# A change to a kernel

A Trainium2 kernel in raw Bass. Each change is traced through the code before it is run; then its result is given, and at the end why.

## The inputs

From the reference program:

~~~python
kernel_name = 'mk_conv_seq_d4_conv_nchw128_e1eb27'
~~~

The reference program's inputs, by name, type and shape:

~~~text
x: float32 [4, 128, 64, 64]
L0_conv_q_w: float32 [128, 128]
L0_conv_q_b: float32 [128]
L0_conv_v_w: float32 [128, 128]
L0_conv_v_b: float32 [128]
L0_conv_lw1_w: float32 [32, 128]
L0_conv_lw1_b: float32 [32]
L0_conv_lw2_w: float32 [1, 32]
L0_conv_lw2_b: float32 [1]
L0_conv_bw1_w: float32 [32, 128]
L0_conv_bw1_b: float32 [32]
L0_conv_bw2_w: float32 [1, 32]
L0_conv_bw2_b: float32 [1]
L0_conv_lin_w: float32 [128, 128, 3, 3]
L0_conv_lin_b: float32 [128]
L1_conv_W_in: float32 [128, 256]
L1_conv_K_conv: float32 [128, 1, 3, 3]
L1_conv_b_conv: float32 [128]
L1_conv_gamma: float32 [128]
L1_conv_beta: float32 [128]
L1_conv_W_dt: float32 [128, 136]
L1_conv_b_dt: float32 [136]
L1_conv_W_dtr: float32 [8, 128]
L1_conv_b_dtr: float32 [128]
L1_conv_A_log: float32 [128, 64]
L1_conv_D_param: float32 [128]
L1_conv_W_out: float32 [128, 128]
L2_conv_Wf: float32 [1, 128]
L2_conv_bf: float32 [1]
L2_conv_Wg: float32 [1, 128]
L2_conv_bg: float32 [1]
L2_conv_Wh: float32 [128, 128]
L2_conv_bh: float32 [128]
L3_conv_Win: float32 [512, 128]
L3_conv_conv_w: float32 [256, 1, 4]
L3_conv_conv_b: float32 [256]
L3_conv_Wx: float32 [40, 256]
L3_conv_Wdt: float32 [256, 8]
L3_conv_bdt: float32 [256]
L3_conv_A_log: float32 [256, 16]
L3_conv_D: float32 [256]
L3_conv_Wout: float32 [128, 256]
L3_conv_gn_w: float32 [128]
L3_conv_gn_b: float32 [128]
~~~

## The kernel

This version passes the check below. Parts that the changes do not touch are left out, as marked.

~~~python
from contextlib import ExitStack
import itertools
import numpy as _np
import concourse.bass as bass
from concourse import mybir
F32 = mybir.dt.float32
BF16 = mybir.dt.bfloat16
ALU = mybir.AluOpType
ACT = mybir.ActivationFunctionType
AX = mybir.AxisListType
B, C, H, W = 4, 128, 64, 64
N = H * W
T = N // 128
BANK = 512
NB = N // BANK
ds = bass.ds
def columns(widths):
    at, out = 0, {}
# ... lines 19 to 26 left out
def sparse_attention_layer(nc, x, w, weights_in, first_in, rest_in):
    CH = 1024
    NC = N // CH
# ... lines 30 to 38 left out
    with ctx:
        sb = lambda name, shape, dt=F32: ctx.enter_context(nc.sbuf_tensor("l0_" + name, shape, dt))
        sem = lambda name: ctx.enter_context(nc.semaphore("l0_" + name))
        wt = lambda name: w[:, L0_AT[name]]
# ... lines 43 to 67 left out
        ps = ctx.enter_context(nc.psum_tensor("l0_ps", [128, 8, BANK], F32))
# ... lines 69 to 93 left out
        def _(pe):
# ... lines 95 to 100 left out
            with pe.Fori(0, B) as b:
# ... lines 102 to 113 left out
                for j in range(NB // 2):
                    pe.wait_ge(v_out, b * NB + j + 1)
                    for p in range(2):
                        at = (2 * j + p) * BANK
# ... lines 118 to 127 left out
                for t in range(T):
                    p, at = t // 4 % 2, t // 8 * BANK + t % 4 * 128
# ... lines 130 to 147 left out
                def step(new, old, older, h):
# ... lines 149 to 158 left out
                    def transpose(g):
# ... lines 160 to 162 left out
                        for j in range(4):
                            at = (4 * g + j) * 128
# ... lines 165 to 194 left out
                for j in range(NB):
                    for tap in range(9):
                        dy, dx = tap // 3, tap % 3
                        at = L0_AT["lin_w"].start + tap * C
# ... lines 199 to 269 left out
        def _(dve):
# ... lines 271 to 278 left out
            with dve.Fori(0, B) as b:
# ... lines 280 to 282 left out
                for j in range(NB):
                    dve.wait_ge(v_mm, b * NB + j + 1)
                    nc.vector.tensor_tensor(vT[:, j * BANK:(j + 1) * BANK].rearrange("p (a c) -> p a c", a=4),
                                            ps[:, j, :].rearrange("p (a c) -> p a c", a=4),
                                            wt("v_b").unsqueeze(1).broadcast_to([128, 4, 128]),
                                            ALU.add).then_inc(v_out, 1)
# ... lines 289 to 368 left out
                for j in range(NB):
# ... lines 370 to 374 left out
                    nc.vector.tensor_tensor(part, part, lin[:, j % 2, :], ALU.add).then_inc(residual_done, 1)
# ... lines 376 to 378 left out
S1 = 64
R1 = 8
# ... lines 381 to 393 stand in the diff
    NC = N // CH
    NCH = B * NC
    PAIRS = S1 // 2
# ... lines 397 to 400 left out
    with ctx:
        sb = lambda name, shape, dt=F32: ctx.enter_context(nc.sbuf_tensor("l1_" + name, shape, dt))
        sem = lambda name: ctx.enter_context(nc.semaphore("l1_" + name))
        wt = lambda name: w[:, L1_AT[name]]
        ident = wt("ident")
        half = lambda j: slice(j * BANK, (j + 1) * BANK)
        taps = sb("taps", [128, 9, C])
# ... lines 408 to 415 left out
        du = sb("du", [128, 2, CH])
        duT = sb("duT", [128, 2, BLK, 128])
# ... lines 418 to 424 stand in the diff
        z3, rows_sb = usq, z1[0:S1, :]
        part = z2[0:PARTS * SEL, 0:CH // 2].bitcast(BF16)
# ... lines 427 to 432 left out
        conv_raw = xt[:].rearrange("p s n -> p (s n)")[:, 0:10 * C]
        ps = ctx.enter_context(nc.psum_tensor("l1_ps", [128, 8, BANK], F32))
        flat = lambda a: ps[:, a:a + 2, :].rearrange("p a b -> p (a b)")
        even_in, odd_in, y_sum = flat(0), flat(2), flat(4)
# ... lines 437 to 449 left out
        conv_mm = sem("conv_mm"); silu_out = sem("silu_out"); g_out = sem("g_out")
        b_mm = sem("b_mm"); inp_done = sem("inp_done"); xt_ready = sem("xt_ready"); xt_mm = sem("xt_mm")
        xt_made = sem("xt_made")
# ... lines 453 to 459 stand in the diff
                engine.wait_ge(signal, count)
        def window(unit):
            K, q = divmod(unit, S1)
            n = q // HS if K % 2 else 2 * USES - 1 - q // HS
            first = 4 * (n // 2) + n % 2 + (1 if K % 2 else 2)
            return slice(first, first + CH)
# ... lines 466 to 468 left out
        def along(K):
            return slice(None, None, -1) if K % 2 else slice(None)
        def turned_before(P):
            return P // PAIRS * len(TURNED) + sum(k < P % PAIRS for k in TURNED)
# ... lines 473 to 506 left out
        def _(pe):
# ... lines 508 to 537 left out
            def prep_c(K, p, j):
# ... lines 539 to 542 left out
                nc.tensor.matmul(prep_ps[0:S1, :], wt("c_w"), u[:, p, half(j)], start=True, stop=True).then_inc(bc_mm, 1)
# ... lines 544 to 570 left out
            def convolution(K, j, n):
                if n == 0:
                    at_least(pe, g_out, 2 * K + j)
                b, c = divmod(K, NC)
# ... lines 575 to 579 left out
                c0, c1 = max(0, -dx), min(W, W - dx)
                ins = nc.tensor.matmul(out[:, r0 - first:r1 - first, c0:c1], taps[:, 3 * (dy + 1) + dx + 1, :],
                                       xs[:, r0 + dy:r1 + dy, c0 + dx:c1 + dx], start=n == 0, stop=n == 8)
                if n == 8:
                    ins.then_inc(conv_mm, 1)
            def project(K, j):
                pe.wait_ge(yg_ready, K + 1)
                if j:
                    pe.wait_ge(residual_done, 2 * K + 1)
                elif K + 2 < NCH:
# ... lines 590 to 594 left out
                nc.tensor.matmul(prep_ps, wt("out_w"), yg[:, half(j)], start=True, stop=True).then_inc(out_mm, 1)
# ... lines 596 to 604 left out
            def turn_back(P, odd):
                n = halves_before(P, odd)
                at_least(pe, scan_done, 2 * P + odd - 1)
                by_pool = odd and P % PAIRS in MADE
# ... lines 609 to 616 left out
                    ins.then_inc(xt_mm, 1)
            def add_pair(P, phase):
# ... lines 619 to 631 stand in the diff
                if phase == 1:
                    ins.then_inc(sum_mm, 2)
# ... lines 634 to 654 left out
            for K in range(NCH):
                p = K % 2
                for k in range(PAIRS):
# ... lines 658 to 661 left out
                    if K + 1 < NCH:
# ... lines 663 to 675 left out
                            prep_delta(K + 1, k - 16)
                        if k in (25, 27):
                            prep_duT(K + 1, 1 - p, (k - 25) // 2)
                    if k in (21, 22) and K:
                        project(K - 1, k - 21)
                    if P > 1:
                        add_pair(P - 2, 0)
                    if k + 1 in TURNED:
                        turn_back(P + 1, 0)
                    elif P + 1 < NCH * PAIRS:
# ... lines 686 to 692 left out
                project(NCH - 1, j)
        @block.scalar
# ... lines 695 to 702 stand in the diff
                nc.scalar.activation(root[:], var[:], ACT.Ln)
                act.drain()
                nc.scalar.activation(root[:], root[:], ACT.Exp, scale=-0.5).then_inc(root_ready, 1)
            def add_beta(K, p, j):
                act.wait_ge(u_scaled, 2 * K + j + 1)
                part_u = u[:, p, half(j)]
                nc.scalar.activation(part_u, part_u, ACT.Identity, bias=wt("beta")).then_inc(u_ready, 1)
            def bdt_copy(K, j):
# ... lines 711 to 714 left out
                nc.scalar.activation(rest[:, half(j)], prep_ps[0:DT_AT + R1, :], ACT.Identity,
# ... lines 716 to 731 left out
            def delta_copy(K, p, j):
# ... lines 733 to 736 left out
                nc.scalar.activation(delta[:, p, half(j)], prep_ps, ACT.Relu,
                                     bias=wt("dtr_b")).then_inc(delta_out, 1)
# ... lines 739 to 752 left out
            def silu(K, j):
# ... lines 754 to 756 left out
                nc.scalar.activation(cg[:, half(j)], conv_ps, ACT.Silu, bias=wt("conv_b")).then_inc(silu_out, 1)
                nc.scalar.preload_act_table_set("natural_log_exp_and_others")
            def decays(unit, p):
# ... lines 760 to 765 left out
                nc.scalar.activation(decay[:, unit % DS, :], crossed[:] if q % 2 else delta[:, p, :], ACT.Exp,
                                     scale=wt("A")[:, q:q + 1]).then_inc(decay_ready, 1)
            def turned_input(P, odd, p):
# ... lines 769 to 773 left out
                at = k if odd else SEL + TURNED.index(k)
# ... lines 775 to 785 left out
            nc.scalar.activation(wt("A"), wt("A"), ACT.Exp).then_inc(A_ready, 1)
# ... lines 787 to 850 left out
        def _(pool):
# ... lines 852 to 872 left out
            def soft_max(K, p):
                pool.wait_ge(exp_ln, 3 * K + 3)
                nc.gpsimd.tensor_tensor(delta[:, p, :], delta[:, p, :], z2[:], ALU.add).then_inc(low_ready, 1)
# ... lines 876 to 878 left out
            def soft_sum(K, p):
                pool.wait_ge(low_ready, 2 * K + 2)
                nc.gpsimd.tensor_tensor(delta[:, p, :], delta[:, p, :], z3[:], ALU.add).then_inc(delta_ready, 1)
            def input_rate(K, p):
# ... lines 883 to 892 stand in the diff
                pool.wait_ge(c_in[unit % CS], 16 * (unit // CS) + 16)
                nc.gpsimd.tensor_tensor(hc[:, unit % CS, :], h[:, unit % HS, window(unit)][:, along(K)], hc[:, unit % CS, :],
                                        ALU.mult).then_inc(hc_done, 1)
            def odd_input(P, p):
                K, k = divmod(P, PAIRS)
                if k == MADE[0]:
# ... lines 899 to 914 left out
            if 0 in MADE:
                odd_input(0, 0)
            for K in range(NCH):
                p = K % 2
                for k in range(PAIRS):
                    P = K * PAIRS + k
                    if P + 1 < NCH * PAIRS and (k + 1) % PAIRS in MADE:
                        odd_input(P + 1, p if k + 1 < PAIRS else 1 - p)
                    if K + 1 < NCH and k == 7:
# ... lines 924 to 931 stand in the diff
                        if k == 14:
                            split_rest(K + 1)
# ... lines 934 to 939 left out
                        if k == 22:
# ... lines 941 to 947 stand in the diff
                dve.wait_ge(var_mm, K + 1)
                nc.vector.tensor_scalar(var[:], prep_ps[:, 0:BLK], 1.0 / C, 1e-5, ALU.mult, ALU.add).then_inc(var_rstd, 1)
            def scale_u(K, p, j):
                dve.wait_ge(rstd_mm, 2 * K + j + 1)
                part_u = u[:, p, half(j)]
                nc.vector.scalar_tensor_tensor(out=part_u, in0=part_u, scalar=wt("gamma"), in1=prep_ps, op0=ALU.mult,
                                               op1=ALU.mult).then_inc(u_scaled, 1)
            def bt_copy(K, p):
                dve.wait_ge(bt_mm, K + 1)
                nc.vector.tensor_tensor(BT[:, p, :, :], prep_ps[:, 0:BLK * BTW].rearrange("p (t n) -> p t n", t=BLK),
                                        wt("bt_b").unsqueeze(1).broadcast_to([128, BLK, BTW]),
                                        ALU.add).then_inc(bt_ready, 1)
            def gate_conv(K, j):
                dve.wait_ge(silu_out, 2 * K + j + 1)
# ... lines 962 to 972 stand in the diff
                nc.vector.tensor_tensor(own, own, prep_ps, ALU.add).then_inc(residual_done, 1)
# ... lines 974 to 978 left out
            def scan(P, odd):
                unit = 2 * P + odd
                K, q = divmod(unit, S1)
                if odd or P % PAIRS in TURNED:
# ... lines 983 to 987 left out
                at = last_column(unit - S1) if K % NC else 0
                before = h[:, unit % HS, at:at + 1] if K % NC else zero[:]
                nc.vector.tensor_tensor_scan(h[:, unit % HS, window(unit)][:, along(K)], decay[:, unit % DS, :],
                                             odd_in if odd else even_in, before, ALU.mult, ALU.add).then_inc(scan_done, 1)
# ... lines 992 to 999 left out
            nc.vector.tensor_scalar(wt("A"), wt("A"), -1.0, None, ALU.mult).then_inc(setup, 1)
# ... lines 1001 to 1004 left out
            nc.vector.tensor_tensor(taps[:], conv_raw[:, C:].rearrange("p (t c) -> p t c", c=C),
                                    conv_raw[:, 0:C].unsqueeze(1).broadcast_to([128, 9, C]), ALU.mult).then_inc(taps_ready, 1)
            bt_copy(0, 0)
            even_input(0, 0)
            for K in range(NCH):
                p = K % 2
                for k in range(PAIRS):
                    P = K * PAIRS + k
# ... lines 1013 to 1022 stand in the diff
                    if k in (21, 22) and K:
                        residual(K - 1, k - 21)
                    if K + 1 < NCH:
                        if k == 5:
                            rstds(K + 1)
                        if k in (8, 9):
# ... lines 1029 to 1036 stand in the diff
L2_AT, L2_WIDTH = columns(L2_WEIGHTS)
def rank_one_attention_layer(nc, x, w, weights_in, x_dram):
    BANK_ORDER = [*range(1, NB), 0]
    ctx = ExitStack()
    with ctx:
        sb = lambda name, shape, dt=F32: ctx.enter_context(nc.sbuf_tensor("l2_" + name, shape, dt))
        sem = lambda name: ctx.enter_context(nc.semaphore("l2_" + name))
        wt = lambda name: w[:, L2_AT[name]]
# ... lines 1045 to 1048 left out
        hs = sb("hs", [128, 2, C])
# ... lines 1050 to 1058 left out
        ps = ctx.enter_context(nc.psum_tensor("l2_ps", [128, 8, BANK], F32))
        xb_ready = sem("xb_ready"); bank_free = sem("bank_free")
        g_mm = sem("g_mm"); g_out = sem("g_out"); f_mm = sem("f_mm"); f_out = sem("f_out")
        h_mm = sem("h_mm"); h_out = sem("h_out"); max_ready = sem("max_ready")
        exp_ready = sem("exp_ready"); hs_ready = sem("hs_ready"); tile_mm = sem("tile_mm"); sum_mm = sem("sum_mm")
# ... lines 1064 to 1066 left out
        def _(sp):
            for b in range(B):
                for j in range(0, NB, 2):
                    sp.wait_ge(bank_free, NB + b * NB + j + 2)
                    at = slice(b * N + j * BANK, b * N + (j + 2) * BANK)
                    sp.dma_start(x_dram[:, at], x[:, at]).then_inc(x_stored, 16)
            sp.wait_ge(x_stored, 16 * B * NB // 2)
        @block.tensor
        def _(pe):
            pe.sem_inc(tile_mm, 2)
            pe.wait_ge(weights_in, 16)
            with pe.Fori(0, B) as b:
# ... lines 1079 to 1089 left out
                for n, j in enumerate(BANK_ORDER):
                    pe.wait_ge(g_out, b * NB + n + 1)
# ... lines 1092 to 1097 left out
                def tile(t, s, start=False, stop=False):
                    pe.wait_ge(hs_ready, b * T + t + 1)
                    for j in range(NB):
                        ins = nc.tensor.matmul(ps[:, j, :], hs[:, s, :], E[:, s, j * BANK:(j + 1) * BANK], start=start,
                                               stop=stop)
                        if stop:
                            ins.then_inc(sum_mm, 1)
# ... lines 1105 to 1111 left out
                pe.wait_ge(sum_mm, b * NB + NB)
                pe.sem_inc(tile_mm, 1)
        @block.scalar
        def _(act):
            act.wait_ge(weights_in, 16)
            with act.Fori(0, B) as b:
                for n, j in enumerate(BANK_ORDER):
                    act.wait_ge(g_mm, b * NB + n + 1)
                    nc.scalar.activation(g[:, j * BANK:(j + 1) * BANK], ps[:, j, :], ACT.Identity,
                                         bias=wt("g_b")).then_inc(g_out, 1)
# ... lines 1122 to 1129 left out
        def _(dve):
            dve.sem_inc(bank_free, NB)
            dve.wait_ge(weights_in, 16)
            with dve.Fori(0, B) as b:
                nc.vector.tensor_copy(xb[:], x[:, ds(b * N, N)]).then_inc(xb_ready, 1)
                for n, j in enumerate(BANK_ORDER):
                    if j == 0:
                        dve.wait_ge(f_mm, b + 1)
                        nc.vector.tensor_scalar(f[:], ps[:, 0, 0:T], wt("f_b"), None, ALU.add).then_inc(f_out, 1)
                    dve.wait_ge(g_out, b * NB + n + 1)
# ... lines 1140 to 1152 left out
                for n, j in enumerate(BANK_ORDER):
                    dve.wait_ge(h_mm, b * NB + n + 1)
                    nc.vector.tensor_tensor(hT[:, j * BANK:(j + 1) * BANK].rearrange("p (a c) -> p a c", a=4),
                                            ps[:, j, :].rearrange("p (a c) -> p a c", a=4),
                                            wt("h_b").unsqueeze(1).broadcast_to([128, 4, C]), ALU.add).then_inc(h_out, 1)
# ... lines 1158 to 1164 left out
                for j in range(NB):
                    dve.wait_ge(sum_mm, b * NB + j + 1)
                    part = x[:, ds(b * N + j * BANK, BANK)]
                    nc.vector.tensor_tensor(part, part, ps[:, j, :], ALU.add).then_inc(bank_free, 1)
                dve.drain()
DI = 256
TI = DI // 128
S3 = 16
R3 = 8
K3 = 4
PAD = K3 - 1
GROUP = 32
ODD_AT = S3 // 2
C_AT = S3
# ... lines 1179 to 1185 stand in the diff
    L = B * N
    CH = 1024
    NCH = L // CH
    NK = 2 * NCH
    NS = NK * TI
    PAIRS = S3 // 2
    BLK = CH // 128
    HS, DS, CS, XS = 4, 4, 8, 4
    USES = TI * S3 // HS
    ctx = ExitStack()
    with ctx:
        sb = lambda name, shape, dt=F32: ctx.enter_context(nc.sbuf_tensor("l3_" + name, shape, dt))
        sem = lambda name: ctx.enter_context(nc.semaphore("l3_" + name))
# ... lines 1199 to 1201 left out
        wt = lambda name: w[:, L3_AT[name]]
        ident = wt("ident")
        col = lambda name, i, n=1: w[:, L3_AT[name].start + i:L3_AT[name].start + i + n]
        half = lambda j: slice(j * BANK, (j + 1) * BANK)
# ... lines 1206 to 1208 left out
        slots = lambda at, n: ring[:, at * CH:(at + n) * CH].rearrange("p (s n) -> p s n", s=n)
# ... lines 1210 to 1213 left out
        gate = sb("gate", [128, TI, CH])
# ... lines 1215 to 1217 left out
        duT = sb("duT", [128, 2, BLK, 128])
        BT = sb("BT", [128, 2, BLK, S3])
# ... lines 1220 to 1226 stand in the diff
        recon = sb("recon", [128, CH])
        loaded = sb("loaded", [128, CH])
# ... lines 1229 to 1231 left out
        ps = ctx.enter_context(nc.psum_tensor("l3_ps", [128, 8, BANK], F32))
        flat = lambda a: ps[:, a:a + 2, :].rearrange("p a b -> p (a b)")
        even_in, odd_in, y_sum = flat(0), flat(2), flat(4)
# ... lines 1235 to 1238 left out
        u_mm = sem("u_mm"); u_raw = sem("u_raw"); gate_raw = sem("gate_raw"); u_out = sem("u_out"); z_mm = sem("z_mm"); gate_out = sem("gate_out")
        gate_stored = sem("gate_stored"); gate_loaded = sem("gate_loaded")
# ... lines 1241 to 1245 left out
        b_mm = sem("b_mm"); inp_done = sem("inp_done"); xt_ready = sem("xt_ready"); xt_made = sem("xt_made"); xt_mm = sem("xt_mm")
        decay_ready = sem("decay_ready"); scan_done = sem("scan_done")
# ... lines 1248 to 1254 stand in the diff
            if count > 0:
                engine.wait_ge(signal, count)
        def place(K):
            d, c = divmod(K, NCH)
            return (NCH - 1 - c) * CH if d else c * CH
        forward = lambda K: K < NCH
        in_time = lambda K: forward(K) == (K % 2 == 0)
        def turned(P):
            return P % PAIRS in TURNED3[forward(P // PAIRS // TI)]
        def made(P):
            return P % PAIRS in MADE3[forward(P // PAIRS // TI)]
        turned_before = [0, *itertools.accumulate(int(turned(P)) for P in range(NS * PAIRS))]
        made_before = [0, *itertools.accumulate(int(made(P)) for P in range(NS * PAIRS))]
# ... lines 1268 to 1281 left out
        with nc.Block() as block:
            @block.sync
            def _(sp):
                def load_x(K):
# ... lines 1286 to 1289 left out
                    at = place(K)
# ... lines 1291 to 1293 left out
                def store_rows(K):
                    sp.wait_ge(rest_out, 2 * K + 2)
                    sp.dma_start(rows_dram[K * S3:(K + 1) * S3, :], rest[C_AT:C_AT + S3, :]).then_inc(rows_stored, 16)
# ... lines 1297 to 1310 left out
                def store_gate(S):
                    K, e = divmod(S, TI)
                    sp.wait_ge(gate_out, 2 * S + 2)
                    sp.dma_start(gate_dram[:, e * L + place(K):e * L + place(K) + CH], gate[:, e, :])\
                        .then_inc(gate_stored, 16)
                def load_gate(S):
                    K, e = divmod(S, TI)
                    sp.wait_ge(gated_ready, S - 1)
                    sp.wait_ge(gate_stored, 16 * NCH * TI)
                    at_least(sp, gate_loaded, 16 * (S - NCH * TI))
                    sp.dma_start(gate[:, e, :], gate_dram[:, e * L + place(K):e * L + place(K) + CH])\
                        .then_inc(gate_loaded, 16)
# ... lines 1323 to 1358 left out
            def _(pe):
                def conv(n, some):
# ... lines 1361 to 1365 left out
                    for k in some:
                        at = j * BANK + (k if forward(K) else PAD - k)
# ... lines 1368 to 1371 left out
                def project_z(S, j):
                    K, e = divmod(S, TI)
                    at = PAD + j * BANK
# ... lines 1375 to 1388 left out
                def project_delta(T, j):
                    e = T % TI
                    nc.tensor.matmul([V, U][j], w[DT_AT:DT_AT + R3, L3_AT["dtr_w"].start + e * 128:L3_AT["dtr_w"].start + (e + 1) * 128],
                                     rest[DT_AT:DT_AT + R3, half(j)], start=True, stop=True).then_inc(delta_mm, 1)
                def turn_du(T, j):
                    pe.wait_ge(du_ready, T + 1)
                    for t in range(4):
                        at = j * BANK + t * 128
                        ins = nc.tensor.transpose([V, U][j][:, t * 128:(t + 1) * 128], du[:, T % 2, at:at + 128], ident)
                    ins.then_inc(duT_mm, 1)
                def project_out(K, j):
                    pe.wait_ge(gated_ready, 2 * K + 2)
# ... lines 1401 to 1426 left out
                        ins.then_inc(xt_mm, 1)
                def add_pair(P, phase):
# ... lines 1429 to 1441 stand in the diff
                    if phase == 1:
                        ins.then_inc(sum_mm, 2)
                    else:
                        ins.then_inc(first_half_mm, 1)
                def pieces(S, r):
                    K, e = divmod(S, TI)
                    n = 2 * S + 6
                    more = S + 1 < NS
                    if r == 0 and more:
                        pe.wait_ge(duT_out, 2 * S + 2)
                        if e == 1:
                            pe.wait_ge(rest_out, 2 * K + 4)
                        elif K > 1:
# ... lines 1455 to 1464 left out
                    if r == 2 and forward(K):
# ... lines 1466 to 1479 left out
                    if r == 5:
                        if forward(K):
                            pe.wait_ge(gate_out, 2 * S + 2)
# ... lines 1483 to 1533 left out
                for P in (NS * PAIRS - 2, NS * PAIRS - 1):
# ... lines 1535 to 1539 left out
            @block.scalar
            def _(act):
# ... lines 1542 to 1548 stand in the diff
                    at_least(act, gated_ready, S - 1)
                    at_least(act, gate_stored, 16 * (S - 1))
                    nc.scalar.activation(gate[:, S % TI, half(j)], [V, U][j], ACT.Identity).then_inc(gate_raw, 1)
                def silu_raw(S, n):
                    K, e, j = n // 4, n // 2 % 2, n % 2
                    own = u[:, K % 2, e, half(j)]
                    act.wait_ge(u_raw, S + 1)
                    nc.scalar.activation(own, own, ACT.Silu).then_inc(u_out, 1)
                    own = gate[:, S % TI, half(0)]
                    act.wait_ge(gate_raw, S + 1)
                    nc.scalar.activation(own, own, ACT.Silu).then_inc(gate_out, 1)
# ... lines 1560 to 1566 stand in the diff
                    act.wait_ge(z_mm, 2 * S + j + 1)
                    at_least(act, gated_ready, S - 1)
                    at_least(act, gate_stored, 16 * (S - 1))
                    nc.scalar.activation(gate[:, e, half(j)], [V, U][j], ACT.Silu).then_inc(gate_out, 1)
                def exp_set():
                    nc.scalar.preload_act_table_set("natural_log_exp_and_others")
                def rest_copy(K, j):
# ... lines 1574 to 1578 left out
                    nc.scalar.activation(rest[:, half(j)], [U, V][j], ACT.Copy).then_inc(rest_out, 1)
                def split_high(K):
                    act.wait_ge(rest_out, 2 * K + 2)
                    nc.scalar.activation(part[:], rest[0:PARTS * SEL, :], ACT.Identity,
                                         scale=col("below_top", 0)[0:PARTS * SEL, :]).then_inc(part_ready, 1)
                def split_middle(K):
                    act.wait_ge(rest_ready, K + 1)
                    nc.scalar.activation(part[:], rest[0:PARTS * SEL, :], ACT.Identity,
                                         scale=col("below_top", 1)[0:PARTS * SEL, :]).then_inc(part_ready, 1)
                def delta_copy(T, j):
# ... lines 1589 to 1592 left out
                    nc.scalar.activation(delta[:, T % 2, half(j)], [V, U][j], ACT.Relu,
                                         bias=col("dtr_b", T % TI)).then_inc(delta_out, 1)
# ... lines 1595 to 1607 left out
                def result_copy(K, j):
                    act.wait_ge(out_mm, 2 * K + j + 1)
                    at_least(act, recon_stored, 16 * K)
                    nc.scalar.activation(recon[:, half(j)], [U, V][j], ACT.Copy).then_inc(recon_ready, 1)
                def decays(unit):
# ... lines 1613 to 1618 left out
                    nc.scalar.activation(decay[:, unit % DS, :], (crossed if q % 2 else delta)[:, S % 2, :], ACT.Exp,
                                         scale=col("A", S % TI * S3 + q)).then_inc(decay_ready, 1)
                def turned_input(P, odd):
# ... lines 1622 to 1626 left out
                    n, at = halves_before(P, odd), odd * (S3 // 2) + r
# ... lines 1628 to 1672 left out
                nc.scalar.activation(wt("A"), wt("A"), ACT.Exp).then_inc(A_ready, 1)
# ... lines 1674 to 1703 left out
            def _(pool):
# ... lines 1705 to 1717 left out
                def soft_max(T):
                    pool.wait_ge(exp_ln, 3 * T + 3)
                    nc.gpsimd.tensor_tensor(delta[:, T % 2, :], delta[:, T % 2, :], z2[:], ALU.add).then_inc(max_ready, 1)
                def soft_sum(T):
                    pool.wait_ge(max_ready, T + 1)
                    pool.wait_ge(low_ready, T + 1)
                    nc.gpsimd.tensor_tensor(delta[:, T % 2, :], delta[:, T % 2, :], z3[:], ALU.add).then_inc(delta_ready, 1)
                def input_rate(T):
                    K, e = divmod(T, TI)
                    pool.wait_ge(delta_ready, T + 1)
# ... lines 1728 to 1741 stand in the diff
                    pool.wait_ge(duT_out, 2 * S + 2)
                    pool.wait_ge(bt_ready, K + 1)
# ... lines 1744 to 1746 left out
                    at = S3 // 2 + r
                    nc.gpsimd.tensor_tensor(into, duT[:, S % 2, :, :],
                                            BT[:, K % 2, :, at:at + 1].broadcast_to([128, BLK, 128]),
                                            ALU.mult).then_inc(xt_made, 1)
                def product(unit):
# ... lines 1752 to 1754 left out
                    along = slice(None) if in_time(K) else slice(None, None, -1)
                    nc.gpsimd.tensor_tensor(hc[:, unit % CS, :], h[:, unit % HS, window(unit)][:, along],
                                            hc[:, unit % CS, :], ALU.mult).then_inc(hc_done, 1)
# ... lines 1758 to 1763 left out
                for P in range(NS * PAIRS):
                    S, r = divmod(P, PAIRS)
                    if P + 1 < NS * PAIRS and made(P + 1):
# ... lines 1767 to 1774 stand in the diff
                        if r == 5:
                            split_last(S // TI + 1)
                    if S + 1 < NS:
                        if r == 2:
                            soft_low(S + 1)
                            soft_max(S + 1)
                        if r == 3:
# ... lines 1782 to 1801 stand in the diff
                    dve.wait_ge(recon_loaded, 16 * (K - NCH) + 16)
                    nc.vector.tensor_tensor(recon[:, half(j)], loaded[:, half(j)], [U, V][j], ALU.add).then_inc(recon_ready, 1)
                    dve.wait_ge(recon_ready, 2 * K + j + 1)
                    nc.vector.bn_stats(stats[:, place(K) // BANK + j, :], recon[:, half(j)])
                def even_input(P):
                    S, r = divmod(P, PAIRS)
# ... lines 1808 to 1811 left out
                def scan(P, odd):
# ... lines 1813 to 1823 left out
                    at = last_column(unit - TI * S3) if K % NCH else 0
                    before = h[:, unit % HS, at:at + 1] if K % NCH else zero[:]
                    x_now = odd_in if odd else even_in
                    nc.vector.tensor_tensor_scan(h[:, unit % HS, window(unit)][:, into], decay[:, unit % DS, order],
                                                 x_now[:, order], before, ALU.mult, ALU.add).then_inc(scan_done, 1)
# ... lines 1829 to 1842 left out
                for k in range(K3):
                    nc.vector.tensor_tensor(taps[:, k, :], conv_rows[:, k * DI:(k + 1) * DI], wt("u_w"), ALU.mult)
                dve.wait_ge(A_ready, 1)
                nc.vector.tensor_scalar(wt("A"), wt("A"), -1.0, None, ALU.mult).then_inc(setup, 1)
                bt_copy(0)
                even_input(0)
                for P in range(NS * PAIRS):
                    S, r = divmod(P, PAIRS)
# ... lines 1851 to 1861 stand in the diff
        NF = L // FC
        agg = small[:, 0:2 * B].rearrange("p (b a) -> p b a", b=B)
        dev, gmean, scale, shift, std = (small[:, (i + 2) * B:(i + 3) * B] for i in range(5))
        pairs = lambda at: ring[:, at * FC:(at + 2) * FC].rearrange("p (s n) -> p s n", s=2)
# ... lines 1866 to 1869 left out
        with nc.Block() as block:
            @block.sync
            def _(sp):
                def load(i):
                    at = slice(i * FC, (i + 1) * FC)
                    sp.dma_start(buf[:, i % 2, :], recon_dram[:, at]).then_inc(buf_in[i % 2], 16)
                    sp.dma_start(skip[:, i % 2, :], x_dram[:, at]).then_inc(buf_in[i % 2], 16)
# ... lines 1877 to 1906 left out
            def _(dve):
# ... lines 1908 to 1918 left out
                nc.vector.tensor_tensor(dev, dev, agg[:, :, 1], ALU.add).then_inc(norm_steps, 1)
                dve.wait_ge(group_mm, 2)
                nc.vector.tensor_scalar(dev, ps[:, 1, 0:B], 1e-5, None, ALU.add).then_inc(norm_steps, 1)
# ... lines 1922 to 1924 left out
                nc.vector.tensor_scalar(scale, scale, wt("gn_w"), None, ALU.mult)
# ... lines 1926 to 1928 left out
                nc.vector.tensor_scalar(shift, shift, -1.0, wt("gn_b"), ALU.mult, ALU.add).then_inc(norm_steps, 1)
                for i in range(NF):
                    dve.wait_ge(silu_done, i + 1)
                    nc.vector.tensor_tensor(res[:, i % 2, :], res[:, i % 2, :], skip[:, i % 2, :],
                                            ALU.add).then_inc(res_done, 1)
def network(nc, x_in, w0, w1, conv1, w2, w3, conv3, select, out):
    with ExitStack() as ctx:
        sem = lambda name: ctx.enter_context(nc.semaphore(name))
# ... lines 1937 to 1968 left out
def column(a):
    return a[:, None]
# ... lines 1971 to 1981 left out
def layer1_arrays(W_in, K_conv, b_conv, gamma, beta, W_dt, b_dt, W_dtr, b_dtr, A_log, D_param, W_out):
    by_unit = _np.arange(S1).reshape(2, S1 // 2).T.reshape(-1)
    even_B, all_C = slice(R1, R1 + SEL), R1 + S1 + by_unit
    turned_B = [*range(R1 + SEL, R1 + S1), *(R1 + k for k in TURNED)]
    low_rank = _np.zeros((128, C), _np.float32)
    low_rank[DT_AT:DT_AT + R1] = W_dtr
    below_top = _np.zeros((128, 2), _np.float32)
    below_top[SEL:3 * SEL, 0] = 1
    below_top[2 * SEL:3 * SEL, 1] = 1
    entries = [("in_w", 0, W_in[:, :C]), ("bdt_w", DT_AT, W_dt[:, :R1]), ("c_w", 0, W_dt[:, all_C]),
               ("bt_w", 0, W_dt[:, turned_B]), ("bt_b", 0, rows(b_dt[turned_B])), ("dtr_w", 0, low_rank),
               ("out_w", 0, W_out), ("ident", 0, _np.eye(128)), ("ones", 0, _np.ones((128, 1))),
               ("A", 0, _np.where(_np.arange(S1) % 2, _np.roll(A_log[:, by_unit], 64, 0), A_log[:, by_unit])),
# ... lines 1995 to 2001 stand in the diff
def layer2_arrays(Wf, bf, Wg, bg, Wh, bh):
    return packed(L2_AT, L2_WIDTH, [("h_w", 0, Wh.T), ("f_w", 0, Wf.T), ("g_w", 0, Wg.T), ("h_b", 0, rows(bh)),
                                    ("f_b", 0, rows(bf)), ("g_b", 0, rows(bg))])
def layer3_arrays(Win, conv_w, conv_b, Wx, Wdt, bdt, A_log, D, Wout, gn_w, gn_b):
    by_unit = _np.arange(S3).reshape(2, S3 // 2).T.reshape(-1)
    B_rows, C_rows = Wx[R3:R3 + S3], Wx[R3 + S3:]
    entries = [("u_w", 0, Win[:DI].T), ("z_w", 0, Win[DI:].T), ("gn_w", 0, column(gn_w)),
               ("gn_b", 0, column(gn_b)), ("ident", 0, _np.eye(128))]
    for e in range(TI):
        own = slice(e * 128, (e + 1) * 128)
        for a in range(PARTS):
            entries.append(("bc_w", e * 128 + a * SEL, B_rows[:S3 // 2, own].T))
        entries += [("bc_w", e * 128 + DT_AT, Wx[:R3, own].T), ("bc_w", e * 128 + ODD_AT, B_rows[S3 // 2:, own].T),
# ... lines 2015 to 2021 stand in the diff
    below_top = _np.zeros((128, 2), _np.float32)
    below_top[SEL:3 * SEL, 0] = 1
    below_top[2 * SEL:3 * SEL, 1] = 1
    low_rank = _np.zeros((128, DI), _np.float32)
    low_rank[DT_AT:DT_AT + R3] = Wdt.T
    entries += [("dtr_w", 0, low_rank), ("group_mean", 0, group_mean), ("below_top", 0, below_top),
                ("minus_one", 0, _np.full((128, 1), -1))]
    return packed(L3_AT, L3_WIDTH, entries), rows(conv_w[:, 0].T.reshape(K3 * DI))
def one_hot_rows():
    return _np.concatenate([_np.eye(SEL)] * PARTS).astype(mybir.dt.np(BF16))
# ... lines 2032 to 2034 left out
    own = lambda layer: {k[len(layer) + 1:]: _np.asarray(v) for k, v in inputs.items() if k.startswith(layer)}
# ... lines 2036 to 2047 left out
~~~

## The check

Each version is built for the chip and then run in the instruction-level simulator with its race detector on. The run must end, and the outputs must be finite and agree with the reference within bounds. A version can fail by a data race, a semaphore race, a deadlock, NaN or inf, wrong values, a read of memory that it has not written, or a refusal by the build. The simulator fills memory that was never written with NaN and refuses most reads of bytes that still belong to an earlier tile.

## Change 1, to the kernel above

~~~diff
--- before.py
+++ after.py
@@ -381,13 +381,13 @@
 PARTS = 3
 SEL = 32
 DT_AT = PARTS * SEL
-TURNED = (1, 2, 3, 5, 7, 8, 9, 11, 15, 18, 25, 26, 29, 31)
-MADE = (0, 1, 3, 5, 8, 9, 13, 14, 15, 18, 19, 21, 29, 31)
+TURNED = (1, 2, 3, 5, 7, 9, 10, 11, 14, 18, 23, 25, 26, 28, 29, 31)
+MADE = (0, 1, 3, 5, 7, 10, 11, 13, 17, 19, 21, 23, 28, 29, 31)
 FIRST_TURNED = min([(k, 0) for k in TURNED] + [(k, 1) for k in range(S1 // 2) if k not in MADE])
 BTW = SEL + len(TURNED)
 L1_WEIGHTS = [("in_w", C), ("bdt_w", DT_AT + R1), ("c_w", S1), ("bt_w", BTW), ("bt_b", BTW), ("dtr_w", C),
               ("out_w", C), ("ident", C), ("ones", 1), ("A", S1), ("below_top", 2), ("minus_one", 1), ("bdt_b", 1), ("c_b", 1),
-              ("conv_b", 1), ("gamma", 1), ("beta", 1), ("dtr_b", 1), ("D", 1)]
+              ("conv_b", 1), ("gamma", 1), ("beta", 1), ("dtr_b", 1), ("D", C)]
 L1_AT, L1_WIDTH = columns(L1_WEIGHTS)
 def scan_layer(nc, x, w, sel, weights_in, conv_weights):
     CH = 1024
@@ -418,7 +418,7 @@
         BT = sb("BT", [128, 2, BLK, BTW])
         stack = sb("stack", [PARTS * SEL, 2, CH], BF16)
         cg = sb("cg", [128, CH])
-        yg = sb("yg", [128, CH + 4])[:, 2:CH + 2]
+        yg = sb("yg", [128, CH])
         usq = sb("usq", [128, CH])
         rest = sb("rest", [DT_AT + R1, CH])
         z1, z2 = sb("z1", [128, CH + 4])[:, 2:CH + 2], sb("z2", [128, CH])
@@ -453,7 +453,7 @@
         decay_ready = sem("decay_ready"); scan_done = sem("scan_done")
         c_in = [sem(f"c_in_{i}") for i in range(CS)]
         crossed_in = sem("crossed_in"); first_half_mm = sem("first_half_mm")
-        hc_done = sem("hc_done"); sum_mm = sem("sum_mm"); y_out = sem("y_out"); yg_ready = sem("yg_ready")
+        hc_done = sem("hc_done"); sum_mm = sem("sum_mm"); yg_ready = sem("yg_ready")
         out_mm = sem("out_mm"); residual_done = sem("residual_done")
         def at_least(engine, signal, count):
             if count > 0:
@@ -619,13 +619,16 @@
                 K, k = divmod(P, PAIRS)
                 if phase == 0:
                     if k == 0:
-                        at_least(pe, y_out, K)
+                        at_least(pe, yg_ready, K)
                     pe.wait_ge(hc_done, 2 * P + 2)
                     at_least(pe, sum_mm, 2 * P)
                 else:
                     pe.wait_ge(first_half_mm, P + 1)
                 lower, upper = slice(0, 64), slice(64, 128)
                 for own, other, j in ((lower, upper, phase), (upper, lower, 1 - phase)):
+                    if k == 4:
+                        nc.tensor.matmul(ps[own, 4 + j, :], wt("D")[own, own], u[own, P // PAIRS % 2, half(j)],
+                                         start=False, stop=False)
                     for odd, to in enumerate((own, other)):
                         ins = nc.tensor.matmul(ps[to, 4 + j, :], ident[own, own], hc[own, (2 * P + odd) % CS, half(j)],
                                                start=k == 0 and phase == 0, stop=k == PAIRS - 1 and phase == 1)
@@ -695,8 +698,6 @@
         def _(act):
             def u_copy(K, p, j):
                 act.wait_ge(u_mm, 2 * K + j + 1)
-                if j == 0:
-                    at_least(act, y_out, K - 1)
                 nc.scalar.activation(u[:, p, half(j)], prep_ps, ACT.Identity).then_inc(u_out, 1)
             def roots(K):
                 act.wait_ge(var_rstd, 2 * K + 1)
@@ -883,10 +884,6 @@
                 pool.wait_ge(delta_ready, K + 1)
                 pool.wait_ge(u_ready, 2 * K + 2)
                 nc.gpsimd.tensor_tensor(du[:, p, :], delta[:, p, :], u[:, p, :], ALU.mult).then_inc(du_ready, 1)
-            def add_conv(K):
-                pool.wait_ge(g_out, 2 * K + 2)
-                pool.wait_ge(y_out, K + 1)
-                nc.gpsimd.tensor_tensor(yg[:], yg[:], cg[:], ALU.add).then_inc(yg_ready, 1)
             def product(unit):
                 K, q = divmod(unit, S1)
                 pool.wait_ge(scan_done, unit + 1)
@@ -924,8 +921,6 @@
                         newton(K + 1)
                     product(2 * P)
                     product(2 * P + 1)
-                    if k == 4 and K:
-                        add_conv(K - 1)
                     if K + 1 < NCH:
                         if k == 3:
                             squares(K + 1, 1 - p)
@@ -941,7 +936,6 @@
                             soft_sum(K + 1, 1 - p)
                         if k == 23:
                             input_rate(K + 1, 1 - p)
-            add_conv(NCH - 1)
         @block.vector
         def _(dve):
             def rstds(K):
@@ -962,11 +956,11 @@
                 part_g = cg[:, half(j)]
                 nc.vector.scalar_tensor_tensor(out=part_g, in0=conv_ps, scalar=wt("conv_b"), in1=part_g, op0=ALU.add,
                                                op1=ALU.mult).then_inc(g_out, 1)
-            def add_y(K, p):
+            def add_y(K):
                 dve.wait_ge(sum_mm, (K + 1) * S1)
                 at_least(dve, out_mm, 2 * K)
-                nc.vector.scalar_tensor_tensor(out=yg[:], in0=u[:, p, :], scalar=wt("D"), in1=y_sum, op0=ALU.mult,
-                                               op1=ALU.add).then_inc(y_out, 1)
+                dve.wait_ge(g_out, 2 * K + 2)
+                nc.vector.tensor_tensor(yg[:], y_sum, cg[:], ALU.add).then_inc(yg_ready, 1)
             def residual(K, j):
                 dve.wait_ge(out_mm, 2 * K + j + 1)
                 own = x[:, K * CH + j * BANK:K * CH + (j + 1) * BANK]
@@ -1013,10 +1007,10 @@
                     scan(P, 0)
                     scan(P, 1)
                     if k == 1 and K:
-                        add_y(K - 1, 1 - p)
+                        add_y(K - 1)
                     if P + 1 < NCH * PAIRS and k + 1 not in TURNED:
                         even_input(P + 1, p if k + 1 < PAIRS else 1 - p)
-                    if k == 1 and K:
+                    if k == 0 and K:
                         gate_conv(K - 1, 1)
                     if k == 21:
                         gate_conv(K, 0)
@@ -1029,8 +1023,8 @@
                             scale_u(K + 1, 1 - p, k - 8)
                         if k == 15:
                             bt_copy(K + 1, 1 - p)
-            add_y(NCH - 1, (NCH - 1) % 2)
             gate_conv(NCH - 1, 1)
+            add_y(NCH - 1)
             for j in range(2):
                 residual(NCH - 1, j)
 L2_WEIGHTS = [("h_w", C), ("f_w", 1), ("g_w", 1), ("h_b", C), ("f_b", 1), ("g_b", 1)]
@@ -1179,7 +1173,7 @@
 TURNED3 = {True: (6,), False: (3, 6)}
 MADE3 = {True: (2, 6), False: (2, 6)}
 L3_WEIGHTS = [("u_w", DI), ("z_w", DI), ("bc_w", TI * 128), ("dtr_w", DI), ("out_w", DI), ("ident", C),
-              ("A", TI * S3), ("conv_b", TI), ("dtr_b", TI), ("D", TI), ("gn_w", 1), ("gn_b", 1),
+              ("A", TI * S3), ("conv_b", TI), ("dtr_b", TI), ("D", DI), ("gn_w", 1), ("gn_b", 1),
               ("group_mean", C), ("below_top", 2), ("minus_one", 1)]
 L3_AT, L3_WIDTH = columns(L3_WEIGHTS)
 def two_way_scan_layer(nc, x_dram, w, w3, conv3, sel, weights_in, retired, out):
@@ -1220,7 +1214,7 @@
         stack = sb("stack", [PARTS * SEL, 2, CH], BF16)
         z1 = sb("z1", [128, CH + 4])[:, 2:CH + 2]
         z2, z3 = sb("z2", [128, CH]), sb("z3", [128, CH])
-        yg = sb("yg", [128, 3, CH + 4])[:, :, 2:CH + 2]
+        yg = sb("yg", [128, 3, CH])
         rest = sb("rest", [128, CH])
         part = sb("part", [PARTS * SEL, CH], BF16)
         conv_rows = z1[:]
@@ -1248,7 +1242,7 @@
         c_in = [sem(f"c_in_{i}") for i in range(CS)]
         first_half_mm = sem("first_half_mm")
         crossed_in = [sem(f"crossed_in_{i}") for i in range(2)]
-        hc_done = sem("hc_done"); sum_mm = sem("sum_mm"); y_out = sem("y_out"); gated_ready = sem("gated_ready")
+        hc_done = sem("hc_done"); sum_mm = sem("sum_mm"); gated_ready = sem("gated_ready")
         out_mm = sem("out_mm"); recon_ready = sem("recon_ready"); recon_stored = sem("recon_stored")
         recon_loaded = sem("recon_loaded")
         def at_least(engine, signal, count):
@@ -1429,13 +1423,18 @@
                     S, r = divmod(P, PAIRS)
                     if phase == 0:
                         if r == 0:
-                            at_least(pe, y_out, S)
+                            at_least(pe, gated_ready, S)
                         pe.wait_ge(hc_done, 2 * P + 2)
                         at_least(pe, sum_mm, 2 * P)
                     else:
                         pe.wait_ge(first_half_mm, P + 1)
                     lower, upper = slice(0, 64), slice(64, 128)
                     for own, other, j in ((lower, upper, phase), (upper, lower, 1 - phase)):
+                        if r == 4:
+                            K, e = divmod(S, TI)
+                            at = L3_AT["D"].start + e * 128
+                            nc.tensor.matmul(ps[own, 4 + j, :], w[own, at + own.start:at + own.stop],
+                                             u[own, K % 2, e, half(j)], start=False, stop=False)
                         for odd, to in enumerate((own, other)):
                             ins = nc.tensor.matmul(ps[to, 4 + j, :], ident[own, own], hc[own, (2 * P + odd) % CS, half(j)],
                                                    start=r == 0 and phase == 0, stop=r == PAIRS - 1 and phase == 1)
@@ -1542,7 +1541,6 @@
                 def raw_u(n):
                     K, e, j = n // 4, n // 2 % 2, n % 2
                     act.wait_ge(u_mm, n + 1)
-                    at_least(act, y_out, 2 * K + e - 3)
                     nc.scalar.activation(u[:, K % 2, e, half(j)], [U, V][j], ACT.Identity, bias=col("conv_b", e)).then_inc(u_raw, 1)
                 def raw_z(S, j):
                     act.wait_ge(z_mm, 2 * S + j + 1)
@@ -1560,7 +1558,6 @@
                 def silu_u(n):
                     K, e, j = n // 4, n // 2 % 2, n % 2
                     act.wait_ge(u_mm, n + 1)
-                    at_least(act, y_out, 2 * K + e - 3)
                     nc.scalar.activation(u[:, K % 2, e, half(j)], [U, V][j], ACT.Silu, bias=col("conv_b", e)).then_inc(u_out, 1)
                 def silu_z(S, j):
                     e = S % TI
@@ -1728,14 +1725,6 @@
                     pool.wait_ge(u_out, 4 * K + 2 * e + 2)
                     nc.gpsimd.tensor_tensor(du[:, T % 2, :], delta[:, T % 2, :], u[:, K % 2, e, :],
                                             ALU.mult).then_inc(du_ready, 1)
-                def gating(S):
-                    K, e = divmod(S, TI)
-                    pool.wait_ge(y_out, S + 1)
-                    if forward(K):
-                        pool.wait_ge(gate_out, 2 * S + 2)
-                    else:
-                        pool.wait_ge(gate_loaded, 16 * (S - NCH * TI) + 16)
-                    nc.gpsimd.tensor_tensor(yg[:, S % 3, :], yg[:, S % 3, :], gate[:, e, :], ALU.mult).then_inc(gated_ready, 1)
                 def odd_input(P):
                     S, r = divmod(P, PAIRS)
                     K = S // TI
@@ -1767,8 +1756,6 @@
                         odd_input(P + 1)
                     product(2 * P)
                     product(2 * P + 1)
-                    if r == 6 and S:
-                        gating(S - 1)
                     if S % TI == 1 and S // TI + 1 < NK:
                         if r == 1:
                             split_rest(S // TI + 1)
@@ -1782,20 +1769,22 @@
                             soft_sum(S + 1)
                         if r == 4:
                             input_rate(S + 1)
-                gating(NS - 1)
             @block.vector
             def _(dve):
                 def bt_copy(K):
                     dve.wait_ge(bt_mm, K + 1)
                     rest_turned = V[:, 0:BLK * SEL].rearrange("p (t n) -> p t n", t=BLK)
                     nc.vector.tensor_copy(BT[:, K % 2, :, :], rest_turned[:, :, 0:S3]).then_inc(bt_ready, 1)
-                def add_y(S):
+                def gating(S):
                     K, e = divmod(S, TI)
                     dve.wait_ge(sum_mm, (S + 1) * S3)
                     if S >= 3:
                         dve.wait_ge(out_mm, 2 * ((S - 3) // TI) + 2)
-                    nc.vector.scalar_tensor_tensor(out=yg[:, S % 3, :], in0=u[:, K % 2, e, :], scalar=col("D", e),
-                                                   in1=y_sum, op0=ALU.mult, op1=ALU.add).then_inc(y_out, 1)
+                    if forward(K):
+                        dve.wait_ge(gate_out, 2 * S + 2)
+                    else:
+                        dve.wait_ge(gate_loaded, 16 * (S - NCH * TI) + 16)
+                    nc.vector.tensor_tensor(yg[:, S % 3, :], y_sum, gate[:, e, :], ALU.mult).then_inc(gated_ready, 1)
                 def result(K, j):
                     dve.wait_ge(out_mm, 2 * K + j + 1)
                     dve.wait_ge(recon_stored, 16 * K)
@@ -1851,11 +1840,11 @@
                     scan(P, 0)
                     scan(P, 1)
                     if r == 1 and S:
-                        add_y(S - 1)
+                        gating(S - 1)
                     if P + 1 < NS * PAIRS and not turned(P + 1):
                         even_input(P + 1)
                     pieces(S, r)
-                add_y(NS - 1)
+                gating(NS - 1)
                 for j in range(2):
                     result(NK - 1, j)
         FC = 2048
@@ -1995,7 +1984,7 @@
                ("below_top", 0, below_top), ("minus_one", 0, _np.full((128, 1), -1)),
                ("bdt_b", 0, column(_np.concatenate([b_dt[even_B]] * PARTS + [b_dt[:R1]]))),
                ("c_b", 0, column(b_dt[all_C])), ("conv_b", 0, column(b_conv)), ("gamma", 0, column(gamma)),
-               ("beta", 0, column(beta)), ("dtr_b", 0, column(b_dtr)), ("D", 0, column(D_param))]
+               ("beta", 0, column(beta)), ("dtr_b", 0, column(b_dtr)), ("D", 0, _np.diag(D_param))]
     entries += [("bdt_w", a * SEL, W_dt[:, even_B]) for a in range(PARTS)]
     taps = rows(K_conv[:, 0].transpose(1, 2, 0).reshape(9 * C))
     return packed(L1_AT, L1_WIDTH, entries), _np.concatenate([W_in[:, C:], taps], 1)
@@ -2015,7 +2004,7 @@
                     ("bc_w", e * 128 + C_AT, C_rows[by_unit][:, own].T), ("out_w", e * 128, Wout[:, own].T),
                     ("A", e * S3, _np.where(_np.arange(S3) % 2, _np.roll(A_log[own][:, by_unit], 64, 0), A_log[own][:, by_unit])),
                     ("conv_b", e, column(conv_b[own])),
-                    ("dtr_b", e, column(bdt[own])), ("D", e, column(D[own]))]
+                    ("dtr_b", e, column(bdt[own])), ("D", e * 128, _np.diag(D[own]))]
     group_mean = _np.zeros((C, C), _np.float32)
     for first in range(0, C, GROUP):
         group_mean[first:first + GROUP, first:first + GROUP] = 1 / GROUP
~~~

### Trace

1. Hunks in order.
- `TURNED` grows from 14 to 16 entries and `MADE` from 14 to 15. `BTW` becomes 48. Layer 1 `"D"` widens from 1 to 128 columns.
- Layer 1 `yg` loses its 4-column pad; semaphore `y_out` goes.
- `add_pair` (layer 1) waits on `yg_ready`, and adds a D matmul at k == 4 into banks 4 and 5.
- `u_copy` loses its `y_out` wait.
- Pool `add_conv` and its two calls go.
- DVE `add_y` becomes `y_sum + cg` and increments `yg_ready`. `gate_conv(K - 1, 1)` moves from k == 1 to k == 0; the tail order swaps.
- Layer 3: `"D"` becomes 256 columns, `yg` loses its pad, `y_out` goes, `add_pair` gets a D matmul at r == 4, `raw_u` and `silu_u` lose a wait, and `gating` moves from Pool to DVE in place of `add_y`.
- Host arrays: `_np.diag` replaces the D columns.

2. Selection tables. `BLK * BTW` is 8·48 = 384 fp32, inside a 512 bank for `bt_copy`. `turned_B` gives 32 + 16 = 48 columns, matching `bt_w` and `bt_b`. `SEL + TURNED.index(k)` reaches 47. Is the first turned half altered? `FIRST_TURNED` is min((1,0),(2,1)) = (1,0) with both table pairs. `MADE[0]` is still 0, so `odd_input(0, 0)` still runs. `turned_before` derives from the table; the slot counters for `MADE` are left out.

3. Space. Layer 1: BT grows 128 B, weights by 2+2+127 = 131 columns = 524 B, yg shrinks 16 B. Layer 3: 254 columns = 1016 B more, yg 48 B less. Growth is small, and the total cannot be formed from the printed lines.

4. D matmul coverage, layer 1. At phase 0 (own, j) is (lower, 0) and (upper, 1); at phase 1 (lower, 1) and (upper, 0). `ps[own, 4 + j, :]` thus gets each half of each bank exactly once. Operand `wt("D")[own, own]` is a 64x64 diagonal block and `u[own, P // PAIRS % 2, half(j)]` has the same 64 partitions. That yields D·u for the own channels, which matches the removed `u * D + y_sum`, read in the same natural column order. The slot, K % 2, agrees with the old `add_y(K - 1, 1 - p)`.

5. Written bits. `start=k == 0 and phase == 0` starts, per bank, once for the lower and once for the upper partitions: four matmuls covering banks 4 and 5. At k == 4 every column's bit is set, and `start=False` adds, as the Trainium skill states for a matmul without `first_mm`. `ins` is still the last ident matmul, so `first_half_mm` and `sum_mm` mark the end of each phase.

6. Do two row tiles write one bank together? Phase 0: lower rows write only bank 4, upper rows only bank 5, the new matmuls included. Phase 1 swaps them, after `pe.wait_ge(first_half_mm, P + 1)`. The next pair's phase 0 waits `at_least(pe, sum_mm, 2 * P)`. The new matmuls sit after those waits, so no new overlap arises.

7. Is u ready for PE at k == 4? `pe.wait_ge(hc_done, 2 * P + 2)` follows a Pool product of chunk K, and Pool issued `input_rate(K)`, with `pool.wait_ge(u_ready, 2 * K + 2)`, before it. u is therefore final, and the write of u is ordered ahead of the read.

8. The removed `u_copy` wait. `u_copy(K)` overwrites the slot of K-2. The readers left are PE, Pool and the norm steps. The D read of K-2 occurs at PE step k = 6 of chunk K-2. The projection behind `u_mm` for K is prepared in chunk K-1, as the `K + 1 < NCH` block shows, though its exact line is left out. The skill says matmuls start and complete in program order, so `act.wait_ge(u_mm, 2 * K + j + 1)` implies that read is over. PE had also waited on `hc_done` of chunk K-2, which covers Pool's read in `input_rate(K-2)`.

9. `add_y(K)`: its waits are `sum_mm` (K+1)·64, `out_mm` 2K and `g_out` 2K+2. For K = 0 at k == 1 of chunk 1: `gate_conv(0, 0)` ran at k == 21 and `gate_conv(0, 1)` at k == 0 of chunk 1, so g_out = 2 is met by earlier DVE instructions. In the tail, `gate_conv(NCH - 1, 1)` now precedes `add_y`, which is required. Operands: one PSUM, one SBUF input, both from partition 0: legal.

10. Bank reuse and cg. PE at k == 0 waits `yg_ready` ≥ K, raised by the very instruction that reads y_sum of K-1. The old chain also freed cg through `yg_ready`; that count keeps its meaning, now one step earlier. The waits within `silu` are left out. `project` waits `yg_ready` K+1, unchanged.

11. Can the earlier `gate_conv(K - 1, 1)` hang DVE? It waits `silu_out` 2K. `convolution(K - 1, 1)` waits only `g_out` 2K-1, given at k == 21 of chunk K-1, so PE has ten pairs to issue it. A hang would need ACT to place `silu(K - 1, 1)` behind something that needs scans of pair 1 of chunk K. Those ACT lines are left out; nothing printed shows such a cycle.

12. Pair cycle: PE's add of pair 0 of chunk K waits for `add_y(K - 1)` at DVE k == 1, which needs `sum_mm` of the last pair, added at PE step k = 1. Product slots are CS deep, and DVE needs only pairs 0 and 1 scanned. The old `y_out` wait sat at the same place.

13. Layer 3 D matmul. `at = L3_AT["D"].start + e * 128`, columns `at + own.start:at + own.stop`, rows `own`: the diagonal block. `_np.diag(D[own])` at `e * 128` fills it. r == 4 is below PAIRS = 8, once per S. u is ordered by Pool's `input_rate(S)` wait on `u_out` 4K+2e+2.

14. Layer 3 u reuse. `n = 2 * S + 6` gives halves of S+3, which share a slot with S-1. The D read of S-1 is at PE step r = 6 of S-1, before the convs of S. `u_mm` n+1 then closes the removed wait for PE; Pool's du read is covered by `hc_done`, which PE waited for.

15. `gating(S)` on DVE: waits `sum_mm`, `out_mm`, and `gate_out` 2S+2 or `gate_loaded`. The removed Pool waits on `gate_out` and `gate_loaded` are carried over. Is the gate there at r == 1 of S+1? Forward, PE itself waits `gate_out` 2S+2 at r == 5 of S. `silu_z(S)` needs `gated_ready` S-1, given at r == 1 of S-1. Backward, `load_gate(S)` needs the same count; where SP issues it is left out. `gating(NS - 1)` precedes the last `result`, which needs it.

16. Weighing: no printed line shows a fault. The riskiest new access is PE's read of u without the `y_out` guard, closed by `act.wait_ge(u_mm, ...)` with in-order matmul completion. The remaining doubt is a hang in the left-out ACT and SP order. The forecast is a pass.

Verdict before the run: it passes the check (chance of passing: 80 in 100).

### Result

The version passed the check. It also gave the right result on a Trainium2 chip.

## Why change 1 passed

A near version failed with a data race:

~~~text
PsumBankConflict: PSUM bank conflict (core 0): PE WRITE(l1_ps) and the earlier PE WRITE(l1_ps) both use PSUM bank 4, partitions 0-31, and nothing orders them: the earlier instruction is PE instruction #10327 and engine PE is only synchronized with PE instructions through #10321. PSUM collision: two Tensor Engine matmuls from different row tiles (stationary operands at SBUF partitions 64 and 0, tiling mode 64x64) write the same PSUM bank quadrant (partitions 0-63 and 0-63) without ordering. The PE array runs different row tiles of one tiling mode concurrently; on trn2 this is NRT error 1004 (PSUM_COLLISION) at 4 or more fp32 columns per matmul and silently wrong sums at 1-2 columns.
[cut]
~~~

From that version to this one (the hunks that bear on the fault; 3 others are left out):

~~~diff
--- before.py
+++ after.py
@@ -583,7 +583,4 @@
                 if n == 8:
                     ins.then_inc(conv_mm, 1)
-            def add_skip(K, p, j):
-                for own in (slice(0, 64), slice(64, 128)):
-                    nc.tensor.matmul(ps[own, 4 + j, :], wt("D")[own, own], u[own, p, half(j)], start=False, stop=False)
             def project(K, j):
                 pe.wait_ge(yg_ready, K + 1)
@@ -630,4 +627,7 @@
                 lower, upper = slice(0, 64), slice(64, 128)
                 for own, other, j in ((lower, upper, phase), (upper, lower, 1 - phase)):
+                    if k == 4:
+                        nc.tensor.matmul(ps[own, 4 + j, :], wt("D")[own, own], u[own, P // PAIRS % 2, half(j)],
+                                         start=False, stop=False)
                     for odd, to in enumerate((own, other)):
                         ins = nc.tensor.matmul(ps[to, 4 + j, :], ident[own, own], hc[own, (2 * P + odd) % CS, half(j)],
@@ -682,6 +682,4 @@
                     if k in (21, 22) and K:
                         project(K - 1, k - 21)
-                    if k in (4, 6):
-                        add_skip(K, p, k // 6)
                     if P > 1:
                         add_pair(P - 2, 0)
~~~

The easiest place to break it was the PE write of the skip term into `y_sum`, banks 4 and 5, which two row tiles share. In `add_pair`, phase 0 lets the lower row tile write only bank 4 and the upper only bank 5; phase 1 swaps them. The swap waits on `first_half_mm`, and the next pair waits on `at_least(pe, sum_mm, 2 * P)`. The new `ps[own, 4 + j, :]` matmul sits after those waits and uses the same `own` and `j`, so it follows the same schedule.

The near version called `add_skip` before `add_pair(P - 2, 0)`, hence ahead of its `sum_mm` wait, and let both row tiles write bank `4 + j`. The message reports bank 4 of `l1_ps`, row tiles 64 and 0, both on partitions 0-63. The earlier write is likely the last matmul of the previous pair's phase 1 (upper rows into the lower partitions of bank 4), met by the lower matmul of `add_skip`. The near version's layer 3 lines are not printed, and the message as shown does not name that layer.

The deciding rule, in the message and the Trainium skill's PSUM page: different row tiles of one tiling mode must not write one bank quadrant unordered. The matmul's `start=False` adds, because pair 0 has already set the written bits.

The trace in hindsight. The forecast was right. Step 6 decided it: each row tile keeps to its own bank within a phase, and `first_half_mm` and `sum_mm` separate the phases. The recounts hold: 384 columns for `BT`, 524 and 1016 bytes of new weights, ten pairs from k == 21 to 31, and S+3 sharing a `u` slot with S-1.

Step 11's "waits only `g_out` 2K-1" rests on left-out lines of `convolution`. Step 14's r == 6 assumes that layer 3 calls `add_pair` two pairs late, a call not printed. Step 8 leans on the left-out `u_mm` producer. The pass settles the doubts about a hang in ACT and SP order; the chip run gave the right result too.

To carry over. When an accumulating matmul from a 64-row tile is added to a PSUM bank that another row tile also writes, check that it stands after the semaphore wait that orders the two tiles, and that it targets the bank its own tile holds in that phase.
